# Re-chunking of the fp16 hi/lo split across ScalarE, VectorE and GpSimd, its semaphore accounting, and the start-up schedule, in the binary-weight conv kernel

A Trainium2 kernel in raw Bass, reviewed for correctness before it was run.

## The reference

~~~python
import numpy as np
import jax
import jax.numpy as jnp
def _softmax(x, axis=-1):
    return jax.nn.softmax(x, axis=axis)
def _gelu(x):
    return jax.nn.gelu(x, approximate=True)
def _silu(x):
    return jax.nn.silu(x)
def _sigmoid(x):
    return jax.nn.sigmoid(x)
def _layernorm(x, axis=-1, eps=1e-05):
    m = jnp.mean(x, axis=axis, keepdims=True)
    v = jnp.var(x, axis=axis, keepdims=True)
    return (x - m) / jnp.sqrt(v + eps)
def _scatter_add(tgt, idx, src, axis=0):
    return tgt.at[idx].add(src)
def _segment_sum(src, seg, n):
    return jax.ops.segment_sum(src, seg, n)
kernel_name = 'mk_conv_preact_d1_conv_nchw256_r4_00f009'
def setup_inputs(seed: int=0):
    np.random.seed(seed)
    _w = jnp.asarray
    def _rec_inputs():
        import jax
        import jax.numpy as jnp
        _gk = jax.random.key(seed)
        x = -0.0002091 + 1 * jax.random.normal(jax.random.fold_in(_gk, 1), (32, 64, 56, 56), jnp.float32)
        return x
    x = _rec_inputs()
    def _L0_conv_setup():
        import jax, jax.numpy as jnp
        import numpy as np
        BOUND = 1.0
        key = jax.random.key(seed)
        kx, kw = jax.random.split(key)
        x = jax.random.normal(kx, (32, 64, 56, 56), dtype=jnp.float32)
        fan_in = 64 * 3 * 3
        fan_out = 64 * 3 * 3
        std = 2.0 * np.sqrt(2.0 / (fan_in + fan_out))
        W = jax.random.normal(kw, (64, 64, 3, 3), dtype=jnp.float32) * std
        return {'x': x, 'W': W}
    _L0_conv_all = _L0_conv_setup()
    _L0_conv_in = {k: v for k, v in _L0_conv_all.items() if k in ('W',)}
    del _L0_conv_all
    return {'x': x, 'L0_conv_W': _L0_conv_in['W']}
def reference(x, L0_conv_W):
    import jax
    import jax.numpy as jnp
    def _L0_conv_ref(x, W):
        import jax, jax.numpy as jnp
        import numpy as np
        BOUND = 1.0
        cw = jnp.clip(W, -BOUND, BOUND)
        bw = cw + jax.lax.stop_gradient(jnp.sign(W) - cw)
        out = jax.lax.conv_general_dilated(x, bw, window_strides=(1, 1), padding=((1, 1), (1, 1)), dimension_numbers=('NCHW', 'OIHW', 'NCHW'))
        return out
    def _gn(v, G=32, eps=1e-05):
        B_, C_, H_, W_ = v.shape
        g = v.reshape(B_, G, C_ // G, H_, W_)
        m = jnp.mean(g, axis=(2, 3, 4), keepdims=True)
        s = jnp.var(g, axis=(2, 3, 4), keepdims=True)
        return ((g - m) / jnp.sqrt(s + eps)).reshape(v.shape)
    def _ln_c(v, eps=1e-06):
        m = jnp.mean(v, axis=1, keepdims=True)
        s = jnp.var(v, axis=1, keepdims=True)
        return (v - m) / jnp.sqrt(s + eps)
    def _ln_t(v, eps=1e-05):
        m = jnp.mean(v, axis=-1, keepdims=True)
        s = jnp.var(v, axis=-1, keepdims=True)
        return (v - m) / jnp.sqrt(s + eps)
    def _to_tokens(v):
        B_, C_, H_, W_ = v.shape
        return v.reshape(B_, C_, H_ * W_).transpose(0, 2, 1)
    def _from_tokens(t, like):
        B_, C_, H_, W_ = like.shape
        return t.transpose(0, 2, 1).reshape(B_, C_, H_, W_)
    x = x + _L0_conv_ref(_gn(x), L0_conv_W)
    return x
_drawn_inputs = setup_inputs
def setup_inputs(seed=0):
    import zlib
    import numpy as np
    out = dict(_drawn_inputs(seed))
    spreads = {}
    factors = {}
    for name, (base, spread) in spreads.items():
        noise = np.random.default_rng([zlib.crc32(name.encode()), seed]).standard_normal(out[name].shape)
        drawn = base * np.exp(spread * noise) if base else spread * noise
        out[name] = jnp.asarray(drawn.astype(out[name].dtype))
    for name, factor in factors.items():
        out[name] = (out[name] * factor).astype(out[name].dtype)
    return out
~~~

## The kernel before

This version passed the check below.

~~~python
from contextlib import ExitStack
import concourse.bass as bass
from concourse import mybir
F32 = mybir.dt.float32
F16 = mybir.dt.float16
ALU = mybir.AluOpType
ACT = mybir.ActivationFunctionType
GROUPS = 32
EPS = 1e-5
SCALE = 2.0 ** 9
XRING = 4
ORING = 2
TRING = 2
NRING = 2
WARM_UP = 24
def conv_preact_kernel(nc: bass.Bass, x: bass.AP, w: bass.AP, out: bass.AP):
    B, C, H, W = x.shape
    CO, _, KH, KW = w.shape
    assert 2 * C == 128 and CO == C and C // GROUPS == 2 and KH == KW == 3
    assert (C // GROUPS) * H * W * SCALE ** 2 < 65504.0 ** 2
    PAIRS = B // 2
    HW = H * W
    LEAD = 2
    PW = LEAD + W
    PHW = (H + 1) * PW
    BR = 8
    BN = BR * W
    NB = H // BR
    TAPS = KH * KW
    GR = [range(0, 2), range(2, 4), range(4, 6), range(6, 7)]
    NG = len(GR)
    PARTS = [range(0, 2), range(2, NG)]
    NP = len(PARTS)
    def part_of(groups):
        return slice(GR[groups[0]][0] * BN, (GR[groups[-1]][-1] + 1) * BN)
    assert BN <= 512 and H % BR == 0 and GR[-1][-1] == NB - 1
    assert PAIRS % XRING == 0 and PAIRS > XRING and XRING % TRING == 0 and TRING == NRING
    PAIR0, PAIR1, LATER = range(3)
    CHUNKS = [[(0, 9), (9, 17), (17, 25), (25, 41), (41, 56)],
              [(0, 14), (14, 28), (28, 56)],
              [(0, 28), (28, 56)]]
    NF, NS, NR = [len(chunks) for chunks in CHUNKS]
    DVE_B = 3
    PIECE = 14
    def chunks_done(pair, kind, c):
        before = (0, NF, (pair - 2) * NR + NF + NS)[kind]
        return before + c + 1
    def lo_b_done(pair, kind, c):
        return chunks_done(pair, kind, c) - (0 if kind == PAIR0 else NF - DVE_B)
    def chunk_of_row(row, kind):
        return next(c for c, (a, b) in enumerate(CHUNKS[kind]) if a <= row < b)
    x_pairs = x.rearrange("(n b) c h w -> n (b c) (h w)", b=2)
    out_pairs = out.rearrange("(n b) c h w -> n (b c) (h w)", b=2)
    with ExitStack() as ctx:
        def sb(name, shape, dt):
            return ctx.enter_context(nc.sbuf_tensor(name, shape, dt))
        def sem(name):
            return ctx.enter_context(nc.semaphore(name))
        xbuf = sb("xbuf", [128, XRING, HW], F32)
        obuf = sb("obuf", [128, ORING, HW], F32)
        xnorm = sb("xnorm", [128, NRING, HW], F32)
        halves = sb("halves", [128, TRING, 2, PHW], F16)
        w_raw = sb("w_raw", [CO, C * TAPS], F32)
        w_pos = sb("w_pos", [CO, C * TAPS], F32)
        w_sign = sb("w_sign", [CO, TAPS, C], F16)
        w_taps = sb("w_taps", [128, TAPS, CO], F16)
        ident = sb("ident", [CO, CO], F16)
        stats = sb("stats", [128, 2, NB, 6], F32)
        own = sb("own", [128, 2], F32)
        other = sb("other", [128, 2], F32)
        half_mean, neg_mean, half_var, apart, within, var, std, inv, dev = [
            sb(name, [128, 1], F32) for name in
            ("half_mean", "neg_mean", "half_var", "apart", "within", "var", "std", "inv", "dev")]
        coef = sb("coef", [128, XRING, 2], F32)
        zero = sb("zero", [128, 1], F32)
        warm = sb("warm", [128, 1], F32)
        psum = ctx.enter_context(nc.psum_tensor("psum", [128, 8, 512], F32))
        x0_loaded = [sem(f"x0_loaded{g}") for g in range(NG)]
        loaded = [[sem(f"loaded{s}_{h}") for h in range(NP)] for s in range(XRING)]
        stored = [[sem(f"stored{s}_{h}") for h in range(NP)] for s in range(ORING)]
        last_stored = sem("last_stored")
        w_loaded = sem("w_loaded")
        w_step = sem("w_step")
        ident_step = sem("ident_step")
        zero_ready = sem("zero_ready")
        borders_ready = sem("borders_ready")
        w_turned = sem("w_turned")
        w_ready = sem("w_ready")
        blocks_ready = sem("blocks_ready")
        coef_step = sem("coef_step")
        var_ready = sem("var_ready")
        std_ready = sem("std_ready")
        coef_ready = sem("coef_ready")
        xnorm_early = sem("xnorm_early")
        xnorm_ready = sem("xnorm_ready")
        hi_ready = sem("hi_ready")
        hi_a_ready = sem("hi_a_ready")
        lo_a_first = sem("lo_a_first")
        lo_b_last = sem("lo_b_last")
        lo_a_ready = sem("lo_a_ready")
        lo_b_ready = sem("lo_b_ready")
        conv_done = sem("conv_done")
        evacuated = sem("evacuated")
        def rows(t, a, b):
            return t[:, a * W:b * W].rearrange("p (h w) -> p h w", w=W)
        def inner(img, slot, lanes, a, b):
            v = halves[lanes, slot, img, :].rearrange("p (h w) -> p h w", w=PW)
            return v[:, a:b, LEAD:LEAD + W]
        LOW, HIGH, ALL = slice(0, 64), slice(64, 128), slice(0, 128)
        def loads_done(it, s):
            return 16 * (it + 1) if s else 16 * it
        def stores_done(it, s):
            return it * (XRING // ORING) + s // ORING + 1
        block = ctx.enter_context(nc.Block())
        @block.sync
        def _(sp):
            sp.dma_start(w_raw[:], w.rearrange("o c h w -> o (c h w)")).then_inc(w_loaded, 16)
            for g in range(NG):
                part = part_of([g])
                sp.dma_start(xbuf[:, 0, part], x_pairs[0][:, part]).then_inc(x0_loaded[g], 16)
            for s in range(1, XRING):
                for h, groups in enumerate(PARTS):
                    part = part_of(groups)
                    sp.dma_start(xbuf[:, s, part], x_pairs[s][:, part]).then_inc(loaded[s][h], 16)
            def store(pair, s, groups, done):
                sp.wait_ge(evacuated, pair * NG + groups[-1] + 1)
                part = part_of(groups)
                sp.dma_start(out_pairs[pair][:, part], obuf[:, s % ORING, part]).then_inc(done, 16)
            def store_and_load(pair, it, s, first=False):
                for h, groups in enumerate(PARTS):
                    part = part_of(groups)
                    sp.wait_ge(evacuated, pair * NG + groups[-1] + 1)
                    if not first:
                        before = (s - 1) % ORING
                        sp.wait_ge(stored[before][h], 16 * stores_done(it, s - 1))
                    sp.dma_start(xbuf[:, s, part], x_pairs[pair + XRING][:, part]).then_inc(loaded[s][h], 16)
                    store(pair, s, groups, stored[s % ORING][h])
            for s in range(XRING):
                store_and_load(s, 0, s, first=(s == 0))
            with sp.Fori(1, PAIRS // XRING - 1) as it:
                for s in range(XRING):
                    store_and_load(it * XRING + s, it, s)
            for s in range(XRING):
                pair = PAIRS - XRING + s
                if s < XRING - 1:
                    for h, groups in enumerate(PARTS):
                        store(pair, s, groups, stored[s % ORING][h])
                else:
                    for g in range(NG):
                        store(pair, s, [g], last_stored)
            sp.wait_ge(last_stored, 16 * NG)
            for s in range(XRING - ORING - 1, XRING - 1):
                for h in range(NP):
                    sp.wait_ge(stored[s % ORING][h], 16 * stores_done(PAIRS // XRING - 1, s))
        PIECES = H // PIECE
        assert PIECES == NF - 1 and all(b % PIECE == 0 for kind in (PAIR1, LATER) for _, b in CHUNKS[kind])
        def pieces_done(pair, kind, c):
            return c if kind == PAIR0 else pair * PIECES + CHUNKS[kind][c][1] // PIECE
        @block.gpsimd
        def _(pool):
            nc.gpsimd.memset(ident[:], 0.0).then_inc(ident_step, 1)
            pool.wait_ge(ident_step, 1)
            nc.gpsimd.affine_select(out=ident[:], in_=ident[:], compare_op=ALU.not_equal, fill=1.0,
                                    base=0, pattern=[[-1, CO]], channel_multiplier=1).then_inc(ident_step, 1)
            fronts = halves[:].rearrange("p t i (h w) -> p (t i) h w", w=PW)[:, :, :, 0:LEAD]
            nc.gpsimd.memset(fronts, 0.0).then_inc(borders_ready, 1)
            def lo_a(pair, slot, kind, c):
                a, b = CHUNKS[kind][c]
                if kind != LATER:
                    pool.wait_ge(xnorm_early, chunks_done(pair, kind, c))
                pool.wait_ge(hi_ready, chunks_done(pair, kind, c))
                piece = b - a if kind == PAIR0 else PIECE
                for r in range(a, b, piece):
                    nc.gpsimd.tensor_tensor(inner(0, slot, LOW, r, r + piece),
                                            rows(xnorm[LOW, slot, :], r, r + piece),
                                            inner(1, slot, LOW, r, r + piece),
                                            ALU.subtract).then_inc(lo_a_ready, 1)
            def lo_b_of_pair0(c):
                a, b = CHUNKS[PAIR0][c]
                pool.wait_ge(lo_a_ready, pieces_done(0, PAIR0, c))
                nc.gpsimd.tensor_tensor(inner(1, 0, LOW, a, b), rows(xnorm[HIGH, 0, :], a, b),
                                        inner(1, 0, HIGH, a, b), ALU.subtract).then_inc(lo_b_last, 1)
            for c in range(1, NF):
                lo_a(0, 0, PAIR0, c)
                if c >= DVE_B:
                    lo_b_of_pair0(c)
            for c in range(NS):
                lo_a(1, 1, PAIR1, c)
            with pool.Fori(1, PAIRS // TRING) as it:
                for s in range(TRING):
                    for c in range(NR):
                        lo_a(it * TRING + s, s, LATER, c)
        @block.scalar
        def _(act):
            def deviation(pair):
                act.wait_ge(var_ready, pair + 1)
                nc.scalar.activation(std[:], var[:], ACT.Sqrt,
                                     bias=zero[:]).then_inc(std_ready, 1)
            def normalise(pair, s, slot, a, b):
                nc.scalar.activation(xnorm[:, slot, a * W:b * W], xbuf[:, s, a * W:b * W], ACT.Identity,
                                     bias=coef[:, s, 1:2], scale=coef[:, s, 0:1]).then_inc(xnorm_ready, 1)
            def hi(slot, a, b):
                nc.scalar.copy(inner(1, slot, ALL, a, b),
                               rows(xnorm[:, slot, :], a, b)).then_inc(hi_ready, 1)
            def hi_from_x(s, slot, a, b):
                for img, out_lanes, in_lanes, ready in ((1, ALL, ALL, hi_ready), (0, HIGH, LOW, hi_a_ready)):
                    nc.scalar.activation(inner(img, slot, out_lanes, a, b),
                                         rows(xbuf[in_lanes, s, :], a, b), ACT.Identity,
                                         bias=coef[in_lanes, s, 1:2],
                                         scale=coef[in_lanes, s, 0:1]).then_inc(ready, 1)
            def hi_a(slot, a, b):
                nc.scalar.copy(inner(0, slot, HIGH, a, b),
                               rows(xnorm[LOW, slot, :], a, b)).then_inc(hi_a_ready, 1)
            act.wait_ge(zero_ready, 1)
            nc.scalar.activation(warm[:], zero[:], ACT.Sqrt, bias=zero[:])
            act.wait_ge(w_turned, 1)
            nc.scalar.copy(w_taps[:, 0:8, :], psum[:, 0, :].rearrange("p (t o) -> p t o", o=CO)).then_inc(w_ready, 1)
            nc.scalar.copy(w_taps[:, 8, :], psum[:, 1, 0:CO]).then_inc(w_ready, 1)
            deviation(0)
            act.wait_ge(coef_ready, 2)
            for a, b in CHUNKS[PAIR0]:
                hi_from_x(0, 0, a, b)
            def pair_after(pair, s, slot, back):
                deviation(pair)
                act.wait_ge(coef_ready, 2 * (pair + 1))
                act.wait_ge(lo_b_ready, back)
                for a, b in CHUNKS[LATER]:
                    normalise(pair, s, slot, a, b)
                act.wait_ge(conv_done, (pair - TRING + 1) * NB)
                for c, (a, b) in enumerate(CHUNKS[LATER]):
                    act.wait_ge(xnorm_ready, (pair - 2) * NR + c + 1)
                    hi(slot, a, b)
                    hi_a(slot, a, b)
            deviation(1)
            act.wait_ge(coef_ready, 2 * 2)
            for a, b in CHUNKS[PAIR1]:
                hi_from_x(1, 1, a, b)
            act.wait_ge(lo_b_last, NF - DVE_B)
            pair_after(2, 2, 0, DVE_B)
            pair_after(3, 3, 1, lo_b_done(1, PAIR1, NS - 1))
            with act.Fori(1, PAIRS // XRING) as it:
                for s in range(XRING):
                    pair = it * XRING + s
                    pair_after(pair, s, s % TRING, lo_b_done(pair - NRING, LATER, NR - 1))
        @block.vector
        def _(dve):
            nc.vector.memset(zero[:], 0.0).then_inc(zero_ready, 1)
            dve.wait_ge(w_loaded, 16)
            nc.vector.tensor_scalar(w_pos[:], w_raw[:], 0.0, -1.0, ALU.is_gt, ALU.add).then_inc(w_step, 1)
            dve.wait_ge(w_step, 1)
            nc.vector.scalar_tensor_tensor(w_sign[:], w_raw[:].rearrange("o (c t) -> o t c", t=TAPS), 0.0,
                                           w_pos[:].rearrange("o (c t) -> o t c", t=TAPS),
                                           ALU.is_ge, ALU.add).then_inc(w_step, 1)
            def block_stats(s, blocks):
                for n in blocks:
                    nc.vector.bn_stats(stats[:, s % 2, n, :], xbuf[:, s, n * BN:(n + 1) * BN]).then_inc(blocks_ready, 1)
            STEPS = 9
            QUARTER = 0.25 / SCALE ** 2
            def wait_blocks(pair):
                dve.wait_ge(blocks_ready, (pair + 1) * NB)
            def aggregate(s):
                nc.vector.bn_aggr(own[:], stats[:, s % 2]).then_inc(coef_step, 1)
            def swap(pair):
                dve.wait_ge(coef_step, pair * STEPS + 1)
                nc.vector.tensor_scalar(half_mean[:], own[:, 0:1], -0.5, None, ALU.mult).then_inc(coef_step, 1)
                nc.vector.stream_shuffle(other[:], own[:], [i ^ 1 for i in range(32)]).then_inc(coef_step, 1)
                nc.vector.tensor_scalar(half_var[:], own[:, 1:2], 0.5 * QUARTER, EPS * QUARTER,
                                        ALU.mult, ALU.add).then_inc(coef_step, 1)
            def combine(pair):
                dve.wait_ge(coef_step, pair * STEPS + 4)
                nc.vector.tensor_scalar(apart[:], own[:, 0:1], other[:, 0:1], 0.5 * QUARTER ** 0.5,
                                        ALU.subtract, ALU.mult).then_inc(coef_step, 1)
                nc.vector.tensor_scalar(within[:], other[:, 1:2], 0.5 * QUARTER, half_var[:],
                                        ALU.mult, ALU.add).then_inc(coef_step, 1)
                nc.vector.tensor_scalar(neg_mean[:], other[:, 0:1], -0.5, half_mean[:],
                                        ALU.mult, ALU.add).then_inc(coef_step, 1)
            def variance(pair):
                dve.wait_ge(coef_step, pair * STEPS + 7)
                nc.vector.tensor_scalar(var[:], apart[:], apart[:], within[:],
                                        ALU.mult, ALU.add).then_inc(var_ready, 1)
            def inverse(pair):
                dve.wait_ge(std_ready, pair + 1)
                nc.vector.reciprocal(inv[:], std[:]).then_inc(coef_step, 1)
            def newton(pair):
                dve.wait_ge(coef_step, pair * STEPS + 8)
                nc.vector.tensor_scalar(dev[:], var[:], inv[:], std[:], ALU.mult, ALU.add).then_inc(coef_step, 1)
            def scale(pair, s):
                dve.wait_ge(coef_step, pair * STEPS + 9)
                nc.vector.reciprocal(coef[:, s, 0:1], dev[:]).then_inc(coef_ready, 1)
            def bias(pair, s):
                dve.wait_ge(coef_ready, 2 * pair + 1)
                nc.vector.tensor_scalar(coef[:, s, 1:2], neg_mean[:], coef[:, s, 0:1], None,
                                        ALU.mult).then_inc(coef_ready, 1)
            def normalise(s, kind, c):
                pair = slot = s
                a, b = CHUNKS[kind][c]
                dve.wait_ge(coef_ready, 2 * (pair + 1))
                nc.vector.tensor_scalar(xnorm[:, slot, a * W:b * W], xbuf[:, s, a * W:b * W],
                                        coef[:, s, 0:1], coef[:, s, 1:2],
                                        ALU.mult, ALU.add).then_inc(xnorm_early, 1)
            def lo_a_of_first():
                a, b = CHUNKS[PAIR0][0]
                dve.wait_ge(xnorm_early, 1)
                dve.wait_ge(hi_ready, 1)
                nc.vector.tensor_tensor(inner(0, 0, LOW, a, b), rows(xnorm[LOW, 0, :], a, b),
                                        inner(1, 0, LOW, a, b), ALU.subtract).then_inc(lo_a_first, 1)
            def lo_b(pair, slot, kind, c):
                a, b = CHUNKS[kind][c]
                dve.wait_ge(hi_ready, chunks_done(pair, kind, c))
                if kind == PAIR0 and c == 0:
                    dve.wait_ge(lo_a_first, 1)
                else:
                    dve.wait_ge(lo_a_ready, pieces_done(pair, kind, c))
                nc.vector.tensor_tensor(inner(1, slot, LOW, a, b), rows(xnorm[HIGH, slot, :], a, b),
                                        inner(1, slot, HIGH, a, b), ALU.subtract).then_inc(lo_b_ready, 1)
            def evacuate(pair, s, g):
                b0, n = GR[g][0], len(GR[g])
                dve.wait_ge(conv_done, pair * NB + b0 + n)
                x_part = xbuf[:, s, b0 * BN:(b0 + n) * BN].rearrange("p (n m) -> p n m", m=BN)
                out_part = obuf[:, s % ORING, b0 * BN:(b0 + n) * BN].rearrange("p (n m) -> p n m", m=BN)
                nc.vector.scalar_tensor_tensor(out_part, psum[:, b0:b0 + n, 0:BN], 1.0 / SCALE, x_part,
                                               ALU.mult, ALU.add).then_inc(evacuated, 1)
            def stats_of(it, s, blocks):
                for n in blocks:
                    for h, groups in enumerate(PARTS):
                        if n == GR[groups[0]][0]:
                            dve.wait_ge(loaded[s][h], loads_done(it, s))
                    block_stats(s, [n])
            for g, blocks in enumerate(GR):
                dve.wait_ge(x0_loaded[g], 16)
                block_stats(0, blocks)
            wait_blocks(0)
            aggregate(0)
            swap(0)
            combine(0)
            variance(0)
            stats_of(0, 1, [0])
            inverse(0)
            newton(0)
            scale(0, 0)
            bias(0, 0)
            for c in range(3):
                normalise(0, PAIR0, c)
            lo_a_of_first()
            lo_b(0, 0, PAIR0, 0)
            for c in range(3, NF):
                normalise(0, PAIR0, c)
            stats_of(0, 1, [1, 2])
            lo_b(0, 0, PAIR0, 1)
            stats_of(0, 1, [3, 4])
            lo_b(0, 0, PAIR0, 2)
            stats_of(0, 1, [5, 6])
            wait_blocks(1)
            aggregate(1)
            swap(1)
            combine(1)
            variance(1)
            stats_of(0, 2, [0])
            inverse(1)
            newton(1)
            scale(1, 1)
            bias(1, 1)
            for c in range(NS):
                normalise(1, PAIR1, c)
            stats_of(0, 2, [1])
            evacuate(0, 0, 0)
            lo_b(1, 1, PAIR1, 0)
            stats_of(0, 2, [2])
            lo_b(1, 1, PAIR1, 1)
            stats_of(0, 2, [3, 4, 5, 6])
            wait_blocks(2)
            aggregate(2)
            evacuate(0, 0, 1)
            swap(2)
            stats_of(0, 3, [0])
            combine(2)
            variance(2)
            lo_b(1, 1, PAIR1, 2)
            inverse(2)
            evacuate(0, 0, 2)
            newton(2)
            stats_of(0, 3, [1])
            scale(2, 2)
            stats_of(0, 3, [2])
            bias(2, 2)
            stats_of(0, 3, [3, 4, 5, 6])
            wait_blocks(3)
            evacuate(0, 0, 3)
            def pair_step(it, s, lo, coefs, blocks):
                pair = it * XRING + s
                slot1, slot2, slot3 = (s + 1) % TRING, (s + 2) % XRING, (s + 3) % XRING
                turn3 = it + (s + 3) // XRING
                def after_next(step, *args):
                    if coefs:
                        step(*args)
                def third(n):
                    if blocks:
                        stats_of(turn3, slot3, [n])
                if not blocks:
                    for h in range(NP):
                        dve.wait_ge(stored[s % ORING][h], 16 * (stores_done(it, s) - 1))
                after_next(aggregate, slot2)
                third(0)
                after_next(swap, pair + 2)
                third(1)
                after_next(combine, pair + 2)
                evacuate(pair, s, 0)
                third(2)
                after_next(variance, pair + 2)
                if lo:
                    lo_b(pair + 1, slot1, LATER, 0)
                after_next(inverse, pair + 2)
                evacuate(pair, s, 1)
                after_next(newton, pair + 2)
                third(3)
                after_next(scale, pair + 2, slot2)
                third(4)
                after_next(bias, pair + 2, slot2)
                if lo:
                    lo_b(pair + 1, slot1, LATER, 1)
                evacuate(pair, s, 2)
                third(5)
                third(6)
                if blocks:
                    wait_blocks(pair + 3)
                evacuate(pair, s, 3)
            with dve.Fori(0, PAIRS // XRING - 1) as it:
                for p in range(1, XRING + 1):
                    pair_step(it + p // XRING, p % XRING, True, True, True)
            for s in range(1, XRING):
                pair_step(PAIRS // XRING - 1, s, s + 1 < XRING, s + 2 < XRING, False)
        @block.tensor
        def _(pe):
            pe.wait_ge(ident_step, 2)
            pe.wait_ge(w_step, 2)
            for t in range(TAPS):
                for lanes in (LOW, HIGH):
                    mm = pe.matmul(psum[lanes, t // 8, (t % 8) * CO:(t % 8 + 1) * CO],
                                   w_sign[:, t, :], ident[:], start=True, stop=True)
            mm.then_inc(w_turned, 1)
            pe.wait_ge(w_ready, 2)
            for _ in range(WARM_UP):
                for cols in (LOW, HIGH):
                    pe.matmul(psum[cols, 7, 0:7 * CO], w_taps[:, 0, :],
                              w_taps[:, 0:7, :].rearrange("p t o -> p (t o)"), start=True, stop=True)
            ORDER = sorted(range(TAPS), key=lambda t: abs(t // KW - 1))
            def convolve(pair, slot, kind, banks_used=True):
                for n in range(NB):
                    last_row = min((n + 1) * BR, H - 1)
                    c = chunk_of_row(last_row, kind)
                    if n == 0 or c != chunk_of_row(min(n * BR, H - 1), kind):
                        pe.wait_ge(hi_a_ready, chunks_done(pair, kind, c))
                        if kind == PAIR0 and c == 0:
                            pe.wait_ge(lo_a_first, 1)
                        else:
                            pe.wait_ge(lo_a_ready, pieces_done(pair, kind, c))
                        if kind == PAIR0 and c >= DVE_B:
                            pe.wait_ge(lo_b_last, c - DVE_B + 1)
                        else:
                            pe.wait_ge(lo_b_ready, lo_b_done(pair, kind, c))
                    if banks_used and n in [g[0] for g in GR]:
                        g = [g[0] for g in GR].index(n)
                        pe.wait_ge(evacuated, (pair - 1) * NG + g + 1)
                    for k, t in enumerate(ORDER):
                        dy, dx = t // KW - 1, t % KW - 1
                        a, b = max(n * BR, -dy), min((n + 1) * BR, H - dy)
                        for img, cols in enumerate((LOW, HIGH)):
                            at = (a + dy) * PW + LEAD + dx
                            v = halves[:, slot, img, at:at + (b - a) * PW].rearrange("p (h w) -> p h w", w=PW)
                            mm = pe.matmul(psum[cols, n, (a - n * BR) * W:(b - n * BR) * W], w_taps[:, t, :],
                                           v[:, :, 0:W],
                                           start=(k == 0), stop=(k == TAPS - 1))
                    mm.then_inc(conv_done, 1)
            pe.wait_ge(borders_ready, 1)
            convolve(0, 0, PAIR0, banks_used=False)
            convolve(1, 1, PAIR1)
            with pe.Fori(1, PAIRS // TRING) as it:
                for s in range(TRING):
                    convolve(it * TRING + s, s, LATER)
_INS = ["x", "L0_conv_W"]
def kernel(**inputs):
    import numpy as _np
    import concourse.bacc as _bacc
    from concourse import mybir as _mybir
    from concourse.bass_utils import run_bass_kernel_spmd as _run
    nc = _bacc.Bacc("TRN2", target_bir_lowering=False, num_devices=1)
    arrays, args = {}, []
    for name in _INS:
        a = _np.ascontiguousarray(inputs[name])
        arrays[f"in_{name}_dram"] = a
        args.append(nc.dram_tensor(f"in_{name}_dram", a.shape, _mybir.dt.from_np(a.dtype), kind="ExternalInput").ap())
    shape = tuple(inputs["x"].shape)
    args.append(nc.dram_tensor("out_0_dram", shape, _mybir.dt.float32, kind="ExternalOutput").ap())
    conv_preact_kernel(nc, *args)
    r = _run(nc, [arrays], core_ids=[0])
    return r.results[0]["out_0_dram"]
~~~

## The change

The change replaces the three-kind chunk table with two lists: five uneven chunks for the first pair and four 14-row chunks for every other pair. ScalarE interleaves normalising with the hi copies two chunks ahead. VectorE subtracts two chunks per instruction in steady state and credits both with `len(some)`. GpSimd takes the last lo_b chunks of pairs 0 and 1 and counts them on the shared `lo_b_ready`. The start-up order on VectorE is rearranged, and three more warm-up matmul rounds are issued.

~~~diff
--- before.py
+++ after.py
@@ -11,9 +11,9 @@
 XRING = 4
 ORING = 2
 TRING = 2
 NRING = 2
-WARM_UP = 24
+WARM_UP = 27
 def conv_preact_kernel(nc: bass.Bass, x: bass.AP, w: bass.AP, out: bass.AP):
     B, C, H, W = x.shape
     CO, _, KH, KW = w.shape
     assert 2 * C == 128 and CO == C and C // GROUPS == 2 and KH == KW == 3
@@ -34,22 +34,18 @@
     def part_of(groups):
         return slice(GR[groups[0]][0] * BN, (GR[groups[-1]][-1] + 1) * BN)
     assert BN <= 512 and H % BR == 0 and GR[-1][-1] == NB - 1
     assert PAIRS % XRING == 0 and PAIRS > XRING and XRING % TRING == 0 and TRING == NRING
-    PAIR0, PAIR1, LATER = range(3)
-    CHUNKS = [[(0, 9), (9, 17), (17, 25), (25, 41), (41, 56)],
-              [(0, 14), (14, 28), (28, 56)],
-              [(0, 28), (28, 56)]]
-    NF, NS, NR = [len(chunks) for chunks in CHUNKS]
-    DVE_B = 3
-    PIECE = 14
-    def chunks_done(pair, kind, c):
-        before = (0, NF, (pair - 2) * NR + NF + NS)[kind]
-        return before + c + 1
-    def lo_b_done(pair, kind, c):
-        return chunks_done(pair, kind, c) - (0 if kind == PAIR0 else NF - DVE_B)
-    def chunk_of_row(row, kind):
-        return next(c for c, (a, b) in enumerate(CHUNKS[kind]) if a <= row < b)
+    FIRST = [(0, 9), (9, 17), (17, 25), (25, 41), (41, 56)]
+    REST = [(0, 14), (14, 28), (28, 42), (42, 56)]
+    NF, NR = len(FIRST), len(REST)
+    POOL_B = 3
+    def chunks(first):
+        return FIRST if first else REST
+    def chunks_done(pair, c, first):
+        return c + 1 if first else (pair - 1) * NR + NF + c + 1
+    def chunk_of_row(row, first):
+        return next(c for c, (a, b) in enumerate(chunks(first)) if a <= row < b)
     x_pairs = x.rearrange("(n b) c h w -> n (b c) (h w)", b=2)
     out_pairs = out.rearrange("(n b) c h w -> n (b c) (h w)", b=2)
     with ExitStack() as ctx:
         def sb(name, shape, dt):
@@ -95,9 +91,8 @@
         xnorm_ready = sem("xnorm_ready")
         hi_ready = sem("hi_ready")
         hi_a_ready = sem("hi_a_ready")
         lo_a_first = sem("lo_a_first")
-        lo_b_last = sem("lo_b_last")
         lo_a_ready = sem("lo_a_ready")
         lo_b_ready = sem("lo_b_ready")
         conv_done = sem("conv_done")
         evacuated = sem("evacuated")
@@ -151,46 +146,43 @@
             sp.wait_ge(last_stored, 16 * NG)
             for s in range(XRING - ORING - 1, XRING - 1):
                 for h in range(NP):
                     sp.wait_ge(stored[s % ORING][h], 16 * stores_done(PAIRS // XRING - 1, s))
-        PIECES = H // PIECE
-        assert PIECES == NF - 1 and all(b % PIECE == 0 for kind in (PAIR1, LATER) for _, b in CHUNKS[kind])
-        def pieces_done(pair, kind, c):
-            return c if kind == PAIR0 else pair * PIECES + CHUNKS[kind][c][1] // PIECE
+        def lo_a_done(pair, c, first):
+            return chunks_done(pair, c, first) - 1
         @block.gpsimd
         def _(pool):
             nc.gpsimd.memset(ident[:], 0.0).then_inc(ident_step, 1)
             pool.wait_ge(ident_step, 1)
             nc.gpsimd.affine_select(out=ident[:], in_=ident[:], compare_op=ALU.not_equal, fill=1.0,
                                     base=0, pattern=[[-1, CO]], channel_multiplier=1).then_inc(ident_step, 1)
             fronts = halves[:].rearrange("p t i (h w) -> p (t i) h w", w=PW)[:, :, :, 0:LEAD]
             nc.gpsimd.memset(fronts, 0.0).then_inc(borders_ready, 1)
-            def lo_a(pair, slot, kind, c):
-                a, b = CHUNKS[kind][c]
-                if kind != LATER:
-                    pool.wait_ge(xnorm_early, chunks_done(pair, kind, c))
-                pool.wait_ge(hi_ready, chunks_done(pair, kind, c))
-                piece = b - a if kind == PAIR0 else PIECE
-                for r in range(a, b, piece):
-                    nc.gpsimd.tensor_tensor(inner(0, slot, LOW, r, r + piece),
-                                            rows(xnorm[LOW, slot, :], r, r + piece),
-                                            inner(1, slot, LOW, r, r + piece),
-                                            ALU.subtract).then_inc(lo_a_ready, 1)
-            def lo_b_of_pair0(c):
-                a, b = CHUNKS[PAIR0][c]
-                pool.wait_ge(lo_a_ready, pieces_done(0, PAIR0, c))
-                nc.gpsimd.tensor_tensor(inner(1, 0, LOW, a, b), rows(xnorm[HIGH, 0, :], a, b),
-                                        inner(1, 0, HIGH, a, b), ALU.subtract).then_inc(lo_b_last, 1)
+            def lo_a(pair, slot, c, first=False, early=False):
+                a, b = chunks(first)[c]
+                if early:
+                    pool.wait_ge(xnorm_early, chunks_done(pair, c, first))
+                pool.wait_ge(hi_ready, chunks_done(pair, c, first))
+                nc.gpsimd.tensor_tensor(inner(0, slot, LOW, a, b), rows(xnorm[LOW, slot, :], a, b),
+                                        inner(1, slot, LOW, a, b), ALU.subtract).then_inc(lo_a_ready, 1)
+            def lo_b(pair, slot, c, first=False):
+                a, b = chunks(first)[c]
+                pool.wait_ge(lo_a_ready, lo_a_done(pair, c, first))
+                pool.wait_ge(lo_b_ready, chunks_done(pair, c - 1, first))
+                nc.gpsimd.tensor_tensor(inner(1, slot, LOW, a, b), rows(xnorm[HIGH, slot, :], a, b),
+                                        inner(1, slot, HIGH, a, b), ALU.subtract).then_inc(lo_b_ready, 1)
             for c in range(1, NF):
-                lo_a(0, 0, PAIR0, c)
-                if c >= DVE_B:
-                    lo_b_of_pair0(c)
-            for c in range(NS):
-                lo_a(1, 1, PAIR1, c)
+                lo_a(0, 0, c, first=True, early=True)
+                if c >= POOL_B:
+                    lo_b(0, 0, c, first=True)
+            for c in range(NR):
+                lo_a(1, 1, c, early=True)
+                if c >= POOL_B:
+                    lo_b(1, 1, c)
             with pool.Fori(1, PAIRS // TRING) as it:
                 for s in range(TRING):
                     for c in range(NR):
-                        lo_a(it * TRING + s, s, LATER, c)
+                        lo_a(it * TRING + s, s, c)
         @block.scalar
         def _(act):
             def deviation(pair):
                 act.wait_ge(var_ready, pair + 1)
@@ -201,9 +193,10 @@
                                      bias=coef[:, s, 1:2], scale=coef[:, s, 0:1]).then_inc(xnorm_ready, 1)
             def hi(slot, a, b):
                 nc.scalar.copy(inner(1, slot, ALL, a, b),
                                rows(xnorm[:, slot, :], a, b)).then_inc(hi_ready, 1)
-            def hi_from_x(s, slot, a, b):
+            def hi_from_x(s, slot, rows_here):
+                a, b = rows_here
                 for img, out_lanes, in_lanes, ready in ((1, ALL, ALL, hi_ready), (0, HIGH, LOW, hi_a_ready)):
                     nc.scalar.activation(inner(img, slot, out_lanes, a, b),
                                          rows(xbuf[in_lanes, s, :], a, b), ACT.Identity,
                                          bias=coef[in_lanes, s, 1:2],
@@ -217,32 +210,34 @@
             nc.scalar.copy(w_taps[:, 0:8, :], psum[:, 0, :].rearrange("p (t o) -> p t o", o=CO)).then_inc(w_ready, 1)
             nc.scalar.copy(w_taps[:, 8, :], psum[:, 1, 0:CO]).then_inc(w_ready, 1)
             deviation(0)
             act.wait_ge(coef_ready, 2)
-            for a, b in CHUNKS[PAIR0]:
-                hi_from_x(0, 0, a, b)
+            for c in range(NF):
+                hi_from_x(0, 0, FIRST[c])
             def pair_after(pair, s, slot, back):
                 deviation(pair)
                 act.wait_ge(coef_ready, 2 * (pair + 1))
                 act.wait_ge(lo_b_ready, back)
-                for a, b in CHUNKS[LATER]:
-                    normalise(pair, s, slot, a, b)
+                AHEAD = 2
+                for c in range(AHEAD):
+                    normalise(pair, s, slot, *REST[c])
                 act.wait_ge(conv_done, (pair - TRING + 1) * NB)
-                for c, (a, b) in enumerate(CHUNKS[LATER]):
+                for c in range(NR):
                     act.wait_ge(xnorm_ready, (pair - 2) * NR + c + 1)
-                    hi(slot, a, b)
-                    hi_a(slot, a, b)
+                    hi(slot, *REST[c])
+                    hi_a(slot, *REST[c])
+                    if c + AHEAD < NR:
+                        normalise(pair, s, slot, *REST[c + AHEAD])
             deviation(1)
             act.wait_ge(coef_ready, 2 * 2)
-            for a, b in CHUNKS[PAIR1]:
-                hi_from_x(1, 1, a, b)
-            act.wait_ge(lo_b_last, NF - DVE_B)
-            pair_after(2, 2, 0, DVE_B)
-            pair_after(3, 3, 1, lo_b_done(1, PAIR1, NS - 1))
+            for c in range(NR):
+                hi_from_x(1, 1, REST[c])
+            pair_after(2, 2, 0, NF)
+            pair_after(3, 3, 1, chunks_done(1, NR - 1, False))
             with act.Fori(1, PAIRS // XRING) as it:
                 for s in range(XRING):
                     pair = it * XRING + s
-                    pair_after(pair, s, s % TRING, lo_b_done(pair - NRING, LATER, NR - 1))
+                    pair_after(pair, s, s % TRING, chunks_done(pair - NRING, NR - 1, False))
         @block.vector
         def _(dve):
             nc.vector.memset(zero[:], 0.0).then_inc(zero_ready, 1)
             dve.wait_ge(w_loaded, 16)
@@ -290,30 +285,29 @@
             def bias(pair, s):
                 dve.wait_ge(coef_ready, 2 * pair + 1)
                 nc.vector.tensor_scalar(coef[:, s, 1:2], neg_mean[:], coef[:, s, 0:1], None,
                                         ALU.mult).then_inc(coef_ready, 1)
-            def normalise(s, kind, c):
-                pair = slot = s
-                a, b = CHUNKS[kind][c]
-                dve.wait_ge(coef_ready, 2 * (pair + 1))
-                nc.vector.tensor_scalar(xnorm[:, slot, a * W:b * W], xbuf[:, s, a * W:b * W],
+            def normalise(s, c):
+                a, b = chunks(s == 0)[c]
+                dve.wait_ge(coef_ready, 2 * (s + 1))
+                nc.vector.tensor_scalar(xnorm[:, s, a * W:b * W], xbuf[:, s, a * W:b * W],
                                         coef[:, s, 0:1], coef[:, s, 1:2],
                                         ALU.mult, ALU.add).then_inc(xnorm_early, 1)
             def lo_a_of_first():
-                a, b = CHUNKS[PAIR0][0]
+                a, b = FIRST[0]
                 dve.wait_ge(xnorm_early, 1)
                 dve.wait_ge(hi_ready, 1)
                 nc.vector.tensor_tensor(inner(0, 0, LOW, a, b), rows(xnorm[LOW, 0, :], a, b),
                                         inner(1, 0, LOW, a, b), ALU.subtract).then_inc(lo_a_first, 1)
-            def lo_b(pair, slot, kind, c):
-                a, b = CHUNKS[kind][c]
-                dve.wait_ge(hi_ready, chunks_done(pair, kind, c))
-                if kind == PAIR0 and c == 0:
+            def lo_b(pair, slot, some, first=False):
+                a, b = chunks(first)[some[0]][0], chunks(first)[some[-1]][1]
+                dve.wait_ge(hi_ready, chunks_done(pair, some[-1], first))
+                if first and some[0] == 0:
                     dve.wait_ge(lo_a_first, 1)
                 else:
-                    dve.wait_ge(lo_a_ready, pieces_done(pair, kind, c))
+                    dve.wait_ge(lo_a_ready, lo_a_done(pair, some[-1], first))
                 nc.vector.tensor_tensor(inner(1, slot, LOW, a, b), rows(xnorm[HIGH, slot, :], a, b),
-                                        inner(1, slot, HIGH, a, b), ALU.subtract).then_inc(lo_b_ready, 1)
+                                        inner(1, slot, HIGH, a, b), ALU.subtract).then_inc(lo_b_ready, len(some))
             def evacuate(pair, s, g):
                 b0, n = GR[g][0], len(GR[g])
                 dve.wait_ge(conv_done, pair * NB + b0 + n)
                 x_part = xbuf[:, s, b0 * BN:(b0 + n) * BN].rearrange("p (n m) -> p n m", m=BN)
@@ -338,19 +332,19 @@
             inverse(0)
             newton(0)
             scale(0, 0)
             bias(0, 0)
-            for c in range(3):
-                normalise(0, PAIR0, c)
+            normalise(0, 0)
+            normalise(0, 1)
             lo_a_of_first()
-            lo_b(0, 0, PAIR0, 0)
-            for c in range(3, NF):
-                normalise(0, PAIR0, c)
-            stats_of(0, 1, [1, 2])
-            lo_b(0, 0, PAIR0, 1)
-            stats_of(0, 1, [3, 4])
-            lo_b(0, 0, PAIR0, 2)
-            stats_of(0, 1, [5, 6])
+            lo_b(0, 0, [0], first=True)
+            normalise(0, 2)
+            normalise(0, 3)
+            lo_b(0, 0, [1], first=True)
+            stats_of(0, 1, [1])
+            normalise(0, 4)
+            lo_b(0, 0, [2], first=True)
+            stats_of(0, 1, [2, 3, 4, 5, 6])
             wait_blocks(1)
             aggregate(1)
             swap(1)
             combine(1)
@@ -359,32 +353,30 @@
             inverse(1)
             newton(1)
             scale(1, 1)
             bias(1, 1)
-            for c in range(NS):
-                normalise(1, PAIR1, c)
-            stats_of(0, 2, [1])
+            for c in range(NR):
+                normalise(1, c)
             evacuate(0, 0, 0)
-            lo_b(1, 1, PAIR1, 0)
-            stats_of(0, 2, [2])
-            lo_b(1, 1, PAIR1, 1)
-            stats_of(0, 2, [3, 4, 5, 6])
+            lo_b(1, 1, [0])
+            stats_of(0, 2, [1, 2])
+            lo_b(1, 1, [1])
+            stats_of(0, 2, [3, 4])
+            lo_b(1, 1, [2])
+            evacuate(0, 0, 1)
+            stats_of(0, 2, [5, 6])
             wait_blocks(2)
             aggregate(2)
-            evacuate(0, 0, 1)
             swap(2)
-            stats_of(0, 3, [0])
             combine(2)
             variance(2)
-            lo_b(1, 1, PAIR1, 2)
+            stats_of(0, 3, [0])
             inverse(2)
+            newton(2)
+            scale(2, 2)
+            bias(2, 2)
             evacuate(0, 0, 2)
-            newton(2)
-            stats_of(0, 3, [1])
-            scale(2, 2)
-            stats_of(0, 3, [2])
-            bias(2, 2)
-            stats_of(0, 3, [3, 4, 5, 6])
+            stats_of(0, 3, [1, 2, 3, 4, 5, 6])
             wait_blocks(3)
             evacuate(0, 0, 3)
             def pair_step(it, s, lo, coefs, blocks):
                 pair = it * XRING + s
@@ -407,18 +399,18 @@
                 evacuate(pair, s, 0)
                 third(2)
                 after_next(variance, pair + 2)
                 if lo:
-                    lo_b(pair + 1, slot1, LATER, 0)
+                    lo_b(pair + 1, slot1, [0, 1])
                 after_next(inverse, pair + 2)
                 evacuate(pair, s, 1)
                 after_next(newton, pair + 2)
                 third(3)
                 after_next(scale, pair + 2, slot2)
                 third(4)
                 after_next(bias, pair + 2, slot2)
                 if lo:
-                    lo_b(pair + 1, slot1, LATER, 1)
+                    lo_b(pair + 1, slot1, [2, 3])
                 evacuate(pair, s, 2)
                 third(5)
                 third(6)
                 if blocks:
@@ -443,22 +435,19 @@
                 for cols in (LOW, HIGH):
                     pe.matmul(psum[cols, 7, 0:7 * CO], w_taps[:, 0, :],
                               w_taps[:, 0:7, :].rearrange("p t o -> p (t o)"), start=True, stop=True)
             ORDER = sorted(range(TAPS), key=lambda t: abs(t // KW - 1))
-            def convolve(pair, slot, kind, banks_used=True):
+            def convolve(pair, slot, first=False, banks_used=True):
                 for n in range(NB):
                     last_row = min((n + 1) * BR, H - 1)
-                    c = chunk_of_row(last_row, kind)
-                    if n == 0 or c != chunk_of_row(min(n * BR, H - 1), kind):
-                        pe.wait_ge(hi_a_ready, chunks_done(pair, kind, c))
-                        if kind == PAIR0 and c == 0:
+                    c = chunk_of_row(last_row, first)
+                    if n == 0 or c != chunk_of_row(min(n * BR, H - 1), first):
+                        pe.wait_ge(hi_a_ready, chunks_done(pair, c, first))
+                        if first and c == 0:
                             pe.wait_ge(lo_a_first, 1)
                         else:
-                            pe.wait_ge(lo_a_ready, pieces_done(pair, kind, c))
-                        if kind == PAIR0 and c >= DVE_B:
-                            pe.wait_ge(lo_b_last, c - DVE_B + 1)
-                        else:
-                            pe.wait_ge(lo_b_ready, lo_b_done(pair, kind, c))
+                            pe.wait_ge(lo_a_ready, lo_a_done(pair, c, first))
+                        pe.wait_ge(lo_b_ready, chunks_done(pair, c, first))
                     if banks_used and n in [g[0] for g in GR]:
                         g = [g[0] for g in GR].index(n)
                         pe.wait_ge(evacuated, (pair - 1) * NG + g + 1)
                     for k, t in enumerate(ORDER):
@@ -471,13 +460,13 @@
                                            v[:, :, 0:W],
                                            start=(k == 0), stop=(k == TAPS - 1))
                     mm.then_inc(conv_done, 1)
             pe.wait_ge(borders_ready, 1)
-            convolve(0, 0, PAIR0, banks_used=False)
-            convolve(1, 1, PAIR1)
+            convolve(0, 0, first=True, banks_used=False)
+            convolve(1, 1)
             with pe.Fori(1, PAIRS // TRING) as it:
                 for s in range(TRING):
-                    convolve(it * TRING + s, s, LATER)
+                    convolve(it * TRING + s, s)
 _INS = ["x", "L0_conv_W"]
 def kernel(**inputs):
     import numpy as _np
     import concourse.bacc as _bacc
~~~

## The check

The check is the build for the chip, then a run in the instruction-level simulator with its race detector on. The run must end, and the outputs must be finite and agree with the reference within bounds. The ways it can end:

A. it passes
B. a data race: two accesses to the same memory (SBUF, PSUM or DRAM) that nothing orders, a PSUM bank conflict among them
C. a semaphore race: a wait that different increments can meet, or an increment or clear that is not ordered with a wait and can change what the wait sees
D. deadlock or hang: instructions wait on each other for ever, whether the build finds the cycle, the simulator stops, or the run times out
E. NaN or inf turns up in an output or on the way
F. wrong values: finite, but they differ from the reference by more than the check allows
G. a read of memory that was never written or still holds another tile's data, or an access out of bounds
H. the build refuses the kernel: no space, an operand or instruction that the hardware rules do not allow, or a check of the builder such as low-precision accumulation
I. the chip stops the program with an error

## The review, before the run

**`lo_b_ready`, now incremented by two engines (least trusted).**
- Pair 0: VectorE brings it to 1, 2, 3. GpSimd c=3 waits `chunks_done(pair, c - 1, first)` = 3 and makes 4. GpSimd c=4 waits 4 and makes 5.
- Pair 1: VectorE makes 6, 7, 8. GpSimd c=3 waits 8 and makes 9.
- Later pairs add 2 + 2, so pair 2 ends at 13 = `chunks_done(2, 3, False)`.

The handover from GpSimd back to VectorE has no direct wait.
- VectorE's `lo_b(1, 1, [0])` waits `lo_a_ready` >= 5. The fifth increment is GpSimd's `lo_a(1, 1, 0)`, queued after its `lo_b(0, 0, 4)`.
- Pair 2's first lo_b waits `lo_a_ready` >= 10, which is queued after GpSimd's `lo_b(1, 1, 3)`.

Both orders rest on GpSimd completing instructions in order. Each core works through its queue in order and completion joins all eight, so the later increment implies the earlier one. No wait can then be met by the wrong increment.

**Other counts.**
- `hi_ready` and `hi_a_ready`: 5, then 4 per pair, as `chunks_done` states.
- `lo_a_ready`: 4 for pair 0 (chunk 0 uses `lo_a_first`), then 4 per pair, as `lo_a_done` states.
- `xnorm_early`: 5 + 4.
- `xnorm_ready`: 4 per pair from pair 2. At step c, c + 2 normalises (capped at 4) have been issued against a wait for c + 1.
- `blocks_ready`: 7, 14, 21 and 28 at the four start-up `wait_blocks`. `coef_step` stays at 9 per pair.
- Tensor waits jump from 9 to 11 on a +2 increment; waits for 10 and 11 are both met by that one finished instruction.

**xnorm reuse.** ScalarE waits `lo_b_ready` >= 5 for pair 2, 9 for pair 3, and `chunks_done(pair - NRING, NR - 1, False)` later. Each lo_b waited for its lo_a, so every reader two pairs back has finished. Normalising ahead of the `conv_done` wait touches only xnorm.

**halves reuse.** `hi` and `hi_a` follow `conv_done` >= (pair-1)*7. lo_a and lo_b follow `hi_ready`. lo_b overwrites image 1's low lanes only after lo_a has read them; VectorE waits for the last chunk in `some`.

**Same-engine reads.** VectorE lo_b of pairs 0 and 1 reads its own xnorm through `xnorm_early` → GpSimd lo_a → `lo_a_ready`. Chunk 0 goes through `lo_a_first`. GpSimd lo_b waits on its own lo_a, after that lo_a's waits for xnorm and hi.

**xbuf reload.** Part 0 (rows 0–31) reloads after group 1 is evacuated. Block 3 needed row 32, hence chunk 2 of REST or chunk 3 of FIRST, so all readers of those rows are done. Part 1 follows group 3, which needed every chunk.

**Convolution coverage.** REST waits at blocks 0, 1, 3 and 5 need chunks 0, 1, 2 and 3. FIRST waits at 0, 1, 2, 3 and 5. The halo row is included by `last_row`.

**Deadlock.**
- Pair 0: VectorE issues normalise 0 and 1 before lo_b 0, 2 and 3 before lo_b 1, and 4 before lo_b 2. Each GpSimd lo_a it needs can run.
- GpSimd's wait for 8 needs `lo_b(1, 1, [2])`. That precedes `evacuate(0, 0, 1)` and needs only lo_a 7 and hi 8.
- `inverse(2)` needs ScalarE past `hi_from_x` of pair 1, which waits only on coefficients.
- The tail issues lo_b for pairs 14 and 15 exactly once.

**PSUM.** The extra warm-up uses only bank 7. Conv banks keep their `evacuated` waits, and pair 0 starts after `w_ready`.

**Builder.** A compute increment of 2 is new; the Trainium skill's overview describes compute semaphores as stepping by 1. It is the only operand-rule doubt. No removed name (`LATER`, `NS`, `lo_b_last`, `pieces_done`) is still used.

**Numerics and reads.** The hi/lo arithmetic is unchanged. Borders are still zeroed, and all 56 rows are covered by both lists.

Chances: A 81%, B 4%, C 7%, D 2%, E 0.5%, F 1%, G 0.5%, H 3.5%, I 0.5%.

Forecast: A

## The result

The version passed the check.

## Why

**Two writers on `lo_b_ready`.** The older version gave GpSimd its own semaphore, `lo_b_last`. The new one lets VectorE and GpSimd raise `lo_b_ready` in turn.

Towards GpSimd, the turn is kept by `pool.wait_ge(lo_b_ready, chunks_done(pair, c - 1, first))`. GpSimd waits for 3 and 4 in pair 0, and for 8 in pair 1. Together with the order back to VectorE described next, this makes the values 4, 5 and 9 its own.

Towards VectorE there is no direct wait. `lo_b(1, 1, [0])` waits for `lo_a_ready` >= 5. Pair 0 gives four of those increments, so the fifth is pair 1's chunk 0, which GpSimd issues after `lo_b(0, 0, c, first=True)` for c = 4. Pair 2 waits for 10, and the tenth follows GpSimd's pair 1 `lo_b`.

If GpSimd's wait on `lo_b_ready` were left out, its increment for chunk 3 could come before VectorE's for chunk 2. A TensorE wait for 3 would then pass with chunk 2 unfinished (not run).

**Two chunks per instruction.** `.then_inc(lo_b_ready, len(some))` keeps four counts per pair: 5, 9, 13, and so on up to 65 after pair 15. With a fixed increment of 1 all the increments together would come to 9 + 14 × 2 = 37 at most, so the last pair's wait for 65 could never be met, and the run would hang before that (not run). The build and the simulator accepted the increment of 2.

**xnorm rewritten in the same slot.** ScalarE waits for `lo_b_ready` at 5, 9, then `chunks_done(pair - NRING, NR - 1, False)`. This covers the reads of `lo_a` and `lo_b`.

From pair 4 on, ScalarE's own `hi_a` two pairs back is a reader too, and `lo_b` has no wait on `hi_a_ready`.
- Chunks 0 and 1: `evacuate(pair, s, 0)` precedes `after_next(variance, pair + 2)` on VectorE. That evacuation needs blocks 0 and 1, and so `hi_a` chunks 0 and 1.
- Chunks 2 and 3: these are normalised after `act.wait_ge(conv_done, (pair - TRING + 1) * NB)`, which needs the whole convolution two pairs back.

**Normalising two chunks ahead.** At step c, ScalarE waits for c + 1 of the pair's `xnorm_ready` counts and has issued min(c + 2, 4). The wait can always be met.

**Start-up order.** VectorE issues `normalise(0, 2)` before `lo_b(0, 0, [2], first=True)`. Had the `normalise` calls of chunks 2, 3 and 4 all been placed after that `lo_b`, VectorE would wait at the `lo_b` for `lo_a_ready` >= 2. GpSimd's chunk 2 `lo_a` would wait for `xnorm_early` >= 3, which only the later `normalise` calls raise. That is a deadlock (not run). Had `normalise(0, 2)` alone been moved there, `normalise(0, 3)` would have met the wait for 3, and GpSimd could read rows of xnorm not yet written (not run).

**Convolution and reload.** With `REST`, TensorE waits at blocks 0, 1, 3 and 5 for chunks 0 to 3. Block 3 needs row 32, so evacuating group 1 implies that chunk 2 (rows 28–41) is finished. That makes the reload of rows 0–31 of xbuf safe.

**What the evidence does not settle.** One passing run does not show which waits are necessary. It says nothing shown here about speed, so the larger `WARM_UP` and the reordering are unjudged as optimisations.

## On a chip

The return of `lo_b_ready` from GpSimd to VectorE rests on GpSimd completing instructions in order. The Trainium skill's "GPSIMD Engine Reference" supports this: each core takes instructions in turn and completion needs all eight cores, although consecutive instructions are no barrier between cores. Nothing shown reports a chip run of this version or its timing there.

## The review in hindsight

The forecast was right. The deciding step was following `lo_b_ready` in both directions: GpSimd's explicit wait one way, and the position of `lo_a` in GpSimd's queue the other way, with the counts 5, 8, 9 and 10 worked out. The warm-up, block-coverage and reload checks also hold.

One step was incomplete. The review wrote: "Each lo_b waited for its lo_a, so every reader two pairs back has finished." That leaves out ScalarE's `hi_a`, which reads `xnorm[LOW, slot, :]` from pair 2 on.

The order does exist, but in other lines. For chunks 0 and 1, `evacuate(pair, s, 0)` stands before `after_next(variance, pair + 2)`. For chunks 2 and 3, the `conv_done` wait in `pair_after` precedes their `normalise`. Both instructions are also on ScalarE in program order. Listing every reader of xnorm by engine would have shown the gap.

The doubt about a compute increment of 2 was fair to price; the run closed it for the build and the simulator, and nothing shown settles it for a chip.

## What to carry to other kernels

When two engines raise one counting semaphore, trace the handover in both directions with real values: one side may have an explicit wait, while the other rests on a later increment from the same in-order engine. When one instruction stands for several chunks, check that its increment equals the chunks it covers and follow the total to the last trip. When a buffer slot is rewritten, list its readers on every engine, the writer's own included, and name the wait or explicit drain that covers each one.
